# First-layer relative-time stage moved from the Pool engine to the Vector engine, with new landing counts and group-number loads

A Trainium2 kernel in raw Bass, reviewed for correctness before it was run.

## The reference

~~~python
import numpy as np
import jax
import jax.numpy as jnp
def _softmax(x, axis=-1):
    return jax.nn.softmax(x, axis=axis)
def _gelu(x):
    return jax.nn.gelu(x, approximate=True)
def _silu(x):
    return jax.nn.silu(x)
def _sigmoid(x):
    return jax.nn.sigmoid(x)
def _layernorm(x, axis=-1, eps=1e-05):
    m = jnp.mean(x, axis=axis, keepdims=True)
    v = jnp.var(x, axis=axis, keepdims=True)
    return (x - m) / jnp.sqrt(v + eps)
def _scatter_add(tgt, idx, src, axis=0):
    return tgt.at[idx].add(src)
def _segment_sum(src, seg, n):
    return jax.ops.segment_sum(src, seg, n)
kernel_name = 'mk_gnn_resnorm_d2_gnn_r8_0cd9f9'
def setup_inputs(seed: int=0):
    np.random.seed(seed)
    _w = jnp.asarray
    def _rec_inputs():
        import jax
        import jax.numpy as jnp
        _gk = jax.random.key(seed)
        x = -0.0003713 + 1 * jax.random.normal(jax.random.fold_in(_gk, 1), (12500, 128), jnp.float32)
        src = jax.random.randint(jax.random.fold_in(_gk, 2), (400000,), 0, 12500, jnp.int32)
        dst = jax.random.randint(jax.random.fold_in(_gk, 3), (400000,), 0, 12500, jnp.int32)
        _o = jnp.argsort(dst, stable=True)
        src = src[_o]
        dst = dst[_o]
        edge_attr_64 = 0.000135552 + 1.00015 * jax.random.normal(jax.random.fold_in(_gk, 12), (400000, 64), jnp.float32)
        edge_weight = jax.random.uniform(jax.random.fold_in(_gk, 14), (400000,), jnp.float32, 0.0, 999.998)
        node_vec = jax.random.uniform(jax.random.fold_in(_gk, 15), (12500,), jnp.float32, 0.0, 999.994)
        return (x, src, dst, edge_attr_64, edge_weight, node_vec)
    x, src, dst, edge_attr_64, edge_weight, node_vec = _rec_inputs()
    def _L0_gnn_setup():
        import jax, jax.numpy as jnp
        import numpy as np
        import math
        N = 12500
        E = 100000
        IN = 128
        OUT = 128
        MSG = 64
        TDIM = 32
        HEADS = 2
        CH = OUT // HEADS
        EDGE_DIM = MSG + TDIM
        key = jax.random.key(seed)
        ks = jax.random.split(key, 16)
        s = 1.0 / math.sqrt(IN)
        se = 1.0 / math.sqrt(EDGE_DIM)
        return {'x': jax.random.normal(ks[0], (N, IN), jnp.float32), 'last_update': jax.random.uniform(ks[1], (N,), jnp.float32, 0.0, 1000.0), 't': jax.random.uniform(ks[2], (E,), jnp.float32, 0.0, 1000.0), 'msg': jax.random.normal(ks[3], (E, MSG), jnp.float32), 'edge_index': jax.random.randint(ks[4], (2, E), 0, N, jnp.int32), 'time_w': jax.random.normal(ks[5], (TDIM,), jnp.float32), 'time_b': jax.random.normal(ks[6], (TDIM,), jnp.float32) * 0.1, 'Wq': jax.random.normal(ks[7], (IN, OUT), jnp.float32) * s, 'bq': jnp.zeros((OUT,), jnp.float32), 'Wk': jax.random.normal(ks[8], (IN, OUT), jnp.float32) * s, 'bk': jnp.zeros((OUT,), jnp.float32), 'Wv': jax.random.normal(ks[9], (IN, OUT), jnp.float32) * s, 'bv': jnp.zeros((OUT,), jnp.float32), 'We': jax.random.normal(ks[10], (EDGE_DIM, OUT), jnp.float32) * se, 'Wskip': jax.random.normal(ks[11], (IN, OUT), jnp.float32) * s, 'bskip': jnp.zeros((OUT,), jnp.float32)}
    _L0_gnn_all = _L0_gnn_setup()
    _L0_gnn_in = {k: v for k, v in _L0_gnn_all.items() if k in ('time_w', 'time_b', 'Wq', 'bq', 'Wk', 'bk', 'Wv', 'bv', 'We', 'Wskip', 'bskip')}
    del _L0_gnn_all
    def _L1_gnn_setup():
        import jax, jax.numpy as jnp
        import numpy as np
        N_NODES = 12500
        N_EDGES = 200000
        C_IN = 128
        C_OUT = 128
        key = jax.random.key(seed)
        k1, k2, k3, k4, k5, k6 = jax.random.split(key, 6)
        x = jax.random.normal(k1, (N_NODES, C_IN), dtype=jnp.float32)
        rows = jax.random.randint(k2, (N_EDGES,), 0, N_NODES, dtype=jnp.int32)
        cols = jax.random.randint(k3, (N_EDGES,), 0, N_NODES, dtype=jnp.int32)
        vals = jax.random.normal(k4, (N_EDGES,), dtype=jnp.float32)
        W = jax.random.normal(k5, (C_OUT, C_IN), dtype=jnp.float32) / np.sqrt(C_IN)
        b = jax.random.normal(k6, (C_OUT,), dtype=jnp.float32) * 0.01
        return {'x': x, 'rows': rows, 'cols': cols, 'vals': vals, 'W': W, 'b': b}
    _L1_gnn_all = _L1_gnn_setup()
    _L1_gnn_in = {k: v for k, v in _L1_gnn_all.items() if k in ('W', 'b')}
    del _L1_gnn_all
    return {'x': x, 'src': src, 'dst': dst, 'edge_attr_64': edge_attr_64, 'edge_weight': edge_weight, 'node_vec': node_vec, 'L0_gnn_time_w': _L0_gnn_in['time_w'], 'L0_gnn_time_b': _L0_gnn_in['time_b'], 'L0_gnn_Wq': _L0_gnn_in['Wq'], 'L0_gnn_bq': _L0_gnn_in['bq'], 'L0_gnn_Wk': _L0_gnn_in['Wk'], 'L0_gnn_bk': _L0_gnn_in['bk'], 'L0_gnn_Wv': _L0_gnn_in['Wv'], 'L0_gnn_bv': _L0_gnn_in['bv'], 'L0_gnn_We': _L0_gnn_in['We'], 'L0_gnn_Wskip': _L0_gnn_in['Wskip'], 'L0_gnn_bskip': _L0_gnn_in['bskip'], 'L1_gnn_W': _L1_gnn_in['W'], 'L1_gnn_b': _L1_gnn_in['b']}
def reference(x, src, dst, edge_attr_64, edge_weight, node_vec, L0_gnn_time_w, L0_gnn_time_b, L0_gnn_Wq, L0_gnn_bq, L0_gnn_Wk, L0_gnn_bk, L0_gnn_Wv, L0_gnn_bv, L0_gnn_We, L0_gnn_Wskip, L0_gnn_bskip, L1_gnn_W, L1_gnn_b):
    import jax
    import jax.numpy as jnp
    def _L0_gnn_ref(x, last_update, t, msg, edge_index, time_w, time_b, Wq, bq, Wk, bk, Wv, bv, We, Wskip, bskip):
        import jax, jax.numpy as jnp
        import numpy as np
        import math
        N = 12500
        E = 100000
        IN = 128
        OUT = 128
        MSG = 64
        TDIM = 32
        HEADS = 2
        CH = OUT // HEADS
        EDGE_DIM = MSG + TDIM
        src = edge_index[0]
        dst = edge_index[1]
        rel_t = last_update[src] - t
        rel_t_enc = jnp.cos(rel_t[:, None] * time_w[None, :] + time_b)
        edge_attr = jnp.concatenate([rel_t_enc, msg], axis=-1)
        q_all = x @ Wq + bq
        k_all = x @ Wk + bk
        v_all = x @ Wv + bv
        q = q_all[dst].reshape(-1, HEADS, CH)
        k = k_all[src].reshape(-1, HEADS, CH)
        v = v_all[src].reshape(-1, HEADS, CH)
        e = (edge_attr @ We).reshape(-1, HEADS, CH)
        k = k + e
        alpha = jnp.sum(q * k, axis=-1) / math.sqrt(CH)
        m = jax.ops.segment_max(alpha, dst, num_segments=N)
        m = jnp.where(jnp.isfinite(m), m, 0.0)
        ex = jnp.exp(alpha - m[dst])
        denom = jax.ops.segment_sum(ex, dst, num_segments=N)
        a = ex / (denom[dst] + 1e-16)
        out_e = (v + e) * a[:, :, None]
        out = jax.ops.segment_sum(out_e.reshape(-1, HEADS * CH), dst, num_segments=N)
        out = out + x @ Wskip + bskip
        return out
    def _L1_gnn_ref(x, rows, cols, vals, W, b):
        import jax, jax.numpy as jnp
        import numpy as np
        N_NODES = 12500
        N_EDGES = 200000
        C_IN = 128
        C_OUT = 128
        gathered = vals[:, None] * x[cols]
        agg = jax.ops.segment_sum(gathered, rows, num_segments=N_NODES)
        return jnp.einsum('nc,oc->no', agg, W) + b
    edge_index = jnp.stack([src, dst])
    x = _layernorm(x + _L0_gnn_ref(x, node_vec, edge_weight, edge_attr_64, edge_index, L0_gnn_time_w, L0_gnn_time_b, L0_gnn_Wq, L0_gnn_bq, L0_gnn_Wk, L0_gnn_bk, L0_gnn_Wv, L0_gnn_bv, L0_gnn_We, L0_gnn_Wskip, L0_gnn_bskip), axis=-1)
    x = _layernorm(x + _L1_gnn_ref(x, src, dst, edge_weight, L1_gnn_W, L1_gnn_b), axis=-1)
    return x
_drawn_inputs = setup_inputs
def setup_inputs(seed=0):
    import zlib
    import numpy as np
    out = dict(_drawn_inputs(seed))
    spreads = {'L0_gnn_bq': (0.0, 0.1),
     'L0_gnn_bk': (0.0, 0.8),
     'L0_gnn_bv': (0.0, 0.1),
     'L0_gnn_bskip': (0.0, 0.1)}
    factors = {'L0_gnn_time_b': 3.594, 'L1_gnn_b': 8.0}
    for name, (base, spread) in spreads.items():
        noise = np.random.default_rng([zlib.crc32(name.encode()), seed]).standard_normal(out[name].shape)
        drawn = base * np.exp(spread * noise) if base else spread * noise
        out[name] = jnp.asarray(drawn.astype(out[name].dtype))
    for name, factor in factors.items():
        out[name] = (out[name] * factor).astype(out[name].dtype)
    return out
~~~

## The kernel before

This version passed the check below.

Parts that the change does not touch are left out, as marked.

~~~python
from contextlib import ExitStack
import numpy as np
import concourse.bass as bass
from concourse import mybir
F32 = mybir.dt.float32
I32 = mybir.dt.int32
BF16 = mybir.dt.bfloat16
ALU = mybir.AluOpType
ACT = mybir.ActivationFunctionType
AX = mybir.AxisListType
P = 128
G = 4
UNROLL0, UNROLL1 = 16, 8
ROUND = 8
BATCH = 2
BIG = 1e30
MAGIC = 12582912.0
FAR = 2.0 ** 100
PI = float(np.pi)
SEGMENT = 3
PI_BELOW = float(np.nextafter(np.float32(PI), np.float32(0)))
def turns_of(begin, per, loops, tiles, blocks):
# ... lines 23 to 31 left out
def build(nc, x, src, dst, attr, weight, node_vec, time_w, time_b, Wq, bq, Wk, bk, Wv, bv, We, Wskip, bskip, W1, b1, out):
    N, C = x.shape
    E, MSG = attr.shape
    TD = time_w.shape[0]
    HEADS, CH = 2, C // 2
    KV = 2 * C + 1
    NB = -(-N // P)
    NPAD = NB * P
    TAIL = N - (NB - 1) * P
    TILES = E // P
    ST = -(-TILES // G)
    STEPS = -(-(ST + NB - 1) // UNROLL0) * UNROLL0
    STEPS1 = -(-(TILES + NB - 1) // (G * UNROLL1)) * UNROLL1
    GROUPS = STEPS - NB + 1
    GROUPS0 = -(-GROUPS // UNROLL0) * UNROLL0
    ROWS = ROUND * 2
    PAIRS = STEPS1 * G
    BEGIN = 26
    PER = SEGMENT * UNROLL1
    TURNS = turns_of(BEGIN, PER, STEPS1 // UNROLL1, TILES, NB)
    NT_R = len(TURNS)
    SEGS = TURNS[-1][2] + TURNS[-1][3]
    ENDS = BEGIN + -(-SEGS // PER)
    CHUNK = G * UNROLL1
    NCHUNKS = STEPS1 // UNROLL1 + 2
    RING1, MT, SEG_OH = 4, 12, 2
    LOADED = 32 * (STEPS // 8)
    BINS = 112
    COLS = -(-max(GROUPS * G, PAIRS - NB + 1, -(-TILES // 8) * 8) // 8) * 8
    NT = TILES // P
    TREST = TILES - NT * P
    HB = CH + 1
    FB = 7
# ... lines 65 to 67 left out
    with ctx:
        def sb(name, shape, dt=F32):
            return ctx.enter_context(nc.sbuf_tensor(name, shape, dt))
        def sem(name):
            return ctx.enter_context(nc.semaphore(name))
        def sems(name, n):
            return [sem(f"{name}{i}") for i in range(n)]
        q_d = nc.dram_tensor("q_scratch", (NPAD, C), F32).ap()
        kv_d = nc.dram_tensor("kv_scratch", (NPAD, KV), F32).ap()
        xs_d = nc.dram_tensor("xskip_scratch", (NPAD, C), F32).ap()
        TRASH = (TILES + 1) * P
        msg_d = nc.dram_tensor("message_scratch", (TRASH + RING1 * G * P, C + 1), F32).ap()
        msg_pairs = msg_d.rearrange("(r a) c -> r a c", a=2)
        blk_d = nc.dram_tensor("block_scratch", ((PAIRS + CHUNK) * P,), BF16).ap()
        tables_d = nc.dram_tensor("tables_scratch", (P, CHUNK * NCHUNKS, 4), F32).ap()
        walk_d = nc.dram_tensor("walk_scratch", (STEPS, 4), I32).ap()
        nodes_d = nc.dram_tensor("nodes_scratch", (1 + GROUPS * G * P,), F32).ap()
# ... lines 85 to 105 left out
        VS = 2 * ROUND
        QS = 4
# ... lines 108 to 127 left out
        WALK = 4
# ... lines 129 to 135 left out
        KS = 8
# ... lines 137 to 176 left out
        RING_T = 8 * CHUNK
# ... lines 178 to 214 left out
        RAW = (NT + 1) * P
# ... lines 216 to 218 left out
        NODE = 4 * C + 1
        node_row = kv_flat[:, 8 * C:8 * C + 2 * FB * NODE].rearrange("p (k j c) -> p k j c", k=2, j=FB)
        node_x = feat_flat[:, 0:2 * FB * C].rearrange("p (k j c) -> p k j c", k=2, j=FB)
        THIST = -(-TILES // 8) * 8
        h_lo, h_hi = raw[:, 0, 0:THIST], raw[:, 2, 0:THIST]
        h_oh = [[raw[:, 1, 1472 * k + a:1472 * k + b].bitcast(BF16).rearrange("p (t n) -> p t n", t=P) for a, b in ((0, 1024), (1024, 1472))] for k in range(2)]
        hist_room = [0]
        def hist(n, of):
            hist_room[0] += n
            return raw[:, of, (hist_room[0] - n) % RAW:(hist_room[0] - n) % RAW + n]
        RB = NT_R * BINS
        h_diag = hist(NT_R * 56, 0).rearrange("p (r t h) -> p r t h", t=8, h=7)
# ... lines 231 to 248 left out
        banks = [ctx.enter_context(nc.psum_tensor(f"bank{i}", [P, 512], F32)) for i in range(8)]
        alphaT_ps = banks[0][0:ROWS, :]
        featT_ps = banks[1][0:TD + MSG, :]
        e_ps, q_ps = banks[2:4], banks[4:6]
        agg_ps = [banks[6 + j][:, 0:HEADS * HB] for j in range(2)]
        irow_ps, one_ps = banks[7][:, 0:P], banks[7][0:NB, P:P + 1]
        RANKS = SEGMENT * P
        mT_ps, small_ps = banks[0][:, 0:G * ROWS], banks[0][:, 128:128 + 4 * ROWS]
        s_iota, s_const, s_load, s_ident = sem("s_iota"), sem("s_const"), sem("s_load"), sem("s_ident")
        s_const2 = sem("s_const2")
        s_w1t, s_w1c = sem("s_w1t"), sem("s_w1c")
        s_tl = sem("s_tl")
        s_tc, s_tp, s_tw = sem("s_tc"), sem("s_tp"), sem("s_tw")
        s_last, s_cmp, s_walk, s_tab = sem("s_last"), sem("s_cmp"), sem("s_walk"), sem("s_tab")
        s_lut, s_luc = sem("s_lut"), sem("s_luc")
        s_xin, s_xlast = sems("s_xin", 2), sem("s_xlast")
        s_xt, s_xtc, s_proj, s_node, s_xsk = sem("s_xt"), sem("s_xtc"), sem("s_proj"), sem("s_node"), sem("s_xsk")
        s_nout = sems("s_nout", 2)
        s_tdump, s_ndump, s_took, s_gather = sem("s_tdump"), sem("s_ndump"), sems("s_took", ROUND), sems("s_gather", KS)
        s_msg, s_q, s_bc, s_drow = sems("s_msg", KS), sems("s_q", QS), sems("s_bc", QS), sem("s_drow")
        s_oh, s_oht, s_rel0, s_pen, s_gap = sem("s_oh"), sem("s_oht"), sem("s_rel0"), sem("s_pen"), sem("s_gap")
        s_rel, s_arg, s_ang, s_enc, s_feat, s_featc = sem("s_rel"), sem("s_arg"), sem("s_ang"), sem("s_enc"), sem("s_feat"), sem("s_featc")
        s_e, s_qg, s_prod, s_alpha, s_kve = sem("s_e"), sem("s_qg"), sem("s_prod"), sem("s_alpha"), sem("s_kve")
        s_alt, s_fwd, s_bwd, s_small, s_smallc = sem("s_alt"), sem("s_fwd"), sem("s_bwd"), sem("s_small"), sem("s_smallc")
        s_run, s_col, s_new, s_newt, s_shift = sem("s_run"), sem("s_col"), sem("s_new"), sem("s_newt"), sem("s_shift")
        s_drop, s_dropx, s_first, s_keep = sem("s_drop"), sem("s_dropx"), sem("s_first"), sem("s_keep")
        s_ex, s_wv, s_agg, s_acc = sem("s_ex"), sem("s_wv"), sem("s_agg"), sem("s_acc")
        s_wdump, s_steps = sem("s_wdump"), sem("s_steps")
        s_far = sem("s_far")
        s_hist, s_hoh, s_hmm = sem("s_hist"), sem("s_hoh"), sem("s_hmm")
        H_CHUNKS = -(-THIST // P)
        s_fin = sems("s_fin", 2)
        s_f = sems("s_f", 2)
        s_fsq = sem("s_fsq")
# ... lines 283 to 297 left out
        N_LOADS = 15
        F_PARTS = 7
        HALF = (range(0, 4), range(4, FB))
        PIECE = 8
        NDUMPS = 2 + -(-NT // PIECE) + 1
        ANG = 3
        FG = NB // FB
        def wait(eng, s, value):
            if not isinstance(value, int) or value > 0:
                eng.wait_ge(s, value)
        class Step:
            def __init__(self, i, k, unroll=UNROLL0):
                self.i, self.k, self.unroll = i + k // unroll, k % unroll, unroll
                self.s = unroll * self.i + self.k
            def before(self, n):
                return self.s - n + 1
            def batch(self):
                return self.unroll // BATCH * self.i + self.k // BATCH
            def round(self):
                return self.unroll // ROUND * self.i + self.k // ROUND
            def use(self, slots):
                return self.unroll // slots * self.i + self.k // slots + 1
        LOOPS, LOOPS1 = STEPS // UNROLL0, STEPS1 // UNROLL1
# ... lines 321 to 324 left out
        def encodings(st):
            k = st.k % KS
            return feat[:, k:k + BATCH, :, 0:TD].rearrange("p s g c -> p (s g) c")
        def at(i, k, *stages, steps=STEPS, unroll=UNROLL0):
            for stage_of, ahead in stages:
                if exists(Step(i, k + ahead, unroll), steps):
# ... lines 331 to 373 left out
        class Segment:
# ... lines 375 to 380 left out
            def slot(self, n):
                return self.b % n
            def use(self, slots):
                return PER // slots * (self.i - BEGIN) + self.b // slots + 1
            def before(self, n):
# ... lines 386 to 399 left out
        WALK_BANKS = [banks[b] for b in (0, 1, 3, 4, 5, 6, 7)]
        assert len(chunks(TILES - 1)) <= len(WALK_BANKS) and len(chunks(PAIRS)) <= len(WALK_BANKS)
        def node_rounds(eng, body):
# ... lines 403 to 405 left out
            body(FG // 2 - 1)
        def groups_stage(engine, into, st, n):
            if exists(st, STEPS):
                found = nc.values_load_multi_w_load_instructions(grp1_i[0:1, bass.ds(st.s, n)], engines=(engine,), min_val=1, max_val=GROUPS,
                                                                 skip_runtime_bounds_check_because="the table holds numbers of groups")[1]
                for j in range(n):
                    into[st.k + j] = found[j]
        def place_of(group):
            return within((group + (KS - 1)) & (KS - 1), KS - 1)
        def values(engine, row, st, most):
# ... lines 416 to 434 left out
        def _(sp):
# ... lines 436 to 448 left out
            for row, v in ((wrow, time_w), (brow, time_b)):
                sp.dma_start(row[:, :], v.rearrange("(a d) -> a d", a=1).to_broadcast([P, TD])).then_inc(s_load, 16)
            sp.dma_start(W1n[:, :], W1).then_inc(s_load, 16)
            sp.dma_start(b1b[:, :], b1.rearrange("(a c) -> a c", a=1).to_broadcast([P, C])).then_inc(s_load, 16)
# ... lines 453 to 507 left out
            def parity(i):
                return i & 1 if isinstance(i, int) else within(sp.compute_val(i & 1), 1)
            def took_load(st, grp, half, landed=0, formed=0):
                wait(sp, s_took[st.k], landed)
                if st.k == 0:
                    wait(sp, s_rel0, formed)
# ... lines 514 to 516 left out
                sp.dma_start(took[:, bass.ds(slot, 1), :, :].rearrange("p s g a -> p (s g) a"),
                             tables_d[:, bass.ds(grp * G, G), :]).then_inc(s_took[st.k], 16)
            def step_load(st, half, other, landed, formed, freed, rows, walked):
                k, r, n = st.k, st.k % QS, 2 * st.k
                follows = exists(SpStep(st.i + 1, 0), STEPS)
# ... lines 522 to 529 left out
                wait(sp, s_feat, st.before(KS))
                sp.dma_start(feat[:, k, 0, TD:TD + MSG], attr[bass.ds(row, P), :]).then_inc(s_msg[k], 16)
                sp.dma_start(feat[:, k, 1:G, TD:TD + MSG],
                             attr[P:E, :][bass.ds(rest, (G - 1) * P), :].rearrange("(g p) c -> p g c", p=P)).then_inc(s_msg[k], 16)
# ... lines 534 to 542 left out
                if k == ROUND - 1 and follows:
                    sp.wait_ge(s_steps, walked)
                sp.dma_start(drow[n:n + 2, bass.ds(half, 1), :].rearrange("p k e -> p (k e)"), from_prev).then_inc(s_drow, 16)
            def step_loads(i):
                half, other = parity(i), parity(i + 1)
# ... lines 548 to 564 left out
            def chunk_load(m):
# ... lines 566 to 568 left out
                if not isinstance(m, int) or m > 1:
                    sp.wait_ge(s_posw, UNROLL1 * (m - 1) + 1)
                sp.dma_start(ring_t[:, bass.ds(at, CHUNK), :], tables_d[:, bass.ds(m * CHUNK, CHUNK), :]).then_inc(s_chunk, 16)
            def row_load(st):
                wait(sp, s_inblk, st.before(KS))
# ... lines 574 to 598 left out
            ROWS_AHEAD = 12
# ... lines 600 to 632 left out
                         as_blocks(f_out[1])[:, 0:FB - 1, :]).then_inc(s_gout[1], 16)
            sp.dma_start(out[N - TAIL:N, :], as_blocks(f_out[1])[0:TAIL, FB - 1, :]).then_inc(s_gout[1], 16)
            sp.wait_ge(s_gout[0], 16 * (FG // 2))
            sp.wait_ge(s_gout[1], 16 * (FG // 2) + 16)
        @block.gpsimd
        def _(pool):
            pool.iota(icol_i[:, :], pattern=[[0, 1]], base=0, channel_multiplier=1).then_inc(s_iota, 1)
            pool.iota(istep_i[:, :], pattern=[[1, STEPS]], base=0, channel_multiplier=0).then_inc(s_iota, 1)
            for k in range(2):
                pool.wait_ge(s_nout[k], 48 * (FG // 2))
            def rows_load(r, half):
                if not isinstance(r, int) or r > 1:
                    pool.wait_ge(s_rel, ROUND * (r - 1))
                pool.dma_start(group_rows[:, half, :, :], tables_d[:, bass.ds(r * (ROUND * G), ROUND * G), :]).then_inc(s_rows0[half], 16)
            free = {}
            def gather_stage(gr):
                k, half = gr.k % KS, gr.k // ROUND
                if k == 0:
                    pool.wait_ge(s_rows0[half], 16 * (gr.i + 1))
                    if not isinstance(gr.s, int) or gr.s >= KS:
                        _, free[0] = nc.values_load_multi_w_load_instructions(after_i[0:1, bass.ds(gr.s - KS, KS)], engines=(mybir.EngineType.Pool,), min_val=1, max_val=STEPS,
                                                                              skip_runtime_bounds_check_because="the table holds counts of steps")
                if free:
                    pool.wait_ge(s_kve, free[0][k] & 1023)
                pool.nop(nofuse=True)
                for g in range(G):
                    pool.indirect_dma_start(kv[:, k, g, :], None, kv_d,
                                            bass.IndirectOffsetOnAxis(ap=group_rows[:, half, k * G + g, 0:1].bitcast(I32), axis=0)).then_inc(s_gather[k], 16)
            def arg_stage(gr):
                k, half = gr.k % KS, gr.k // ROUND
                for j in range(BATCH):
                    pool.wait_ge(s_gather[k + j], 16 * G * (UNROLL0 // KS * gr.i + gr.k // KS + 1))
                pool.tensor_tensor(rel[:, k * G:(k + BATCH) * G].rearrange("p (s g) -> p s g", g=G), kv[:, k:k + BATCH, :, 2 * C],
                                   group_rows[:, half, k * G:(k + BATCH) * G, 2].rearrange("p (s g) -> p s g", g=G), ALU.subtract).then_inc(s_rel, BATCH)
            def gathers(i):
                for k in range(UNROLL0):
                    gather_stage(Step(i, k))
                    if k % BATCH == 0 and (k or not isinstance(i, int) or i):
                        arg_stage(Step(i, k - BATCH))
                    if k == BATCH and (not isinstance(i, int) or i):
                        rows_load(2 * i + 1, 1)
                    if k == ROUND + BATCH and (not isinstance(i, int) or i < GROUPS0 // UNROLL0 - 1):
                        rows_load(2 * i + 2, 0)
            pool.wait_ge(s_tdump, 16)
            pool.wait_ge(s_zero, 16 * (4 + -(-NT // PIECE)))
            pool.wait_ge(s_tab, 2)
            rows_load(0, 0)
            rows_load(1, 1)
            rounds(pool, gathers, GROUPS0 // UNROLL0)
            arg_stage(Step(GROUPS0 // UNROLL0 - 1, UNROLL0 - BATCH))
            pool.wait_ge(s_acc, STEPS)
            pool.iota(ipair_i, pattern=[[P, PAIRS]], base=0, channel_multiplier=0).then_inc(s_pair, 1)
            pool.wait_ge(s_pair, 1)
            pool.tensor_copy(ipair, ipair_i).then_inc(s_pair, 1)
            pool.wait_ge(s_pair, 2)
            pool.memset(acc1[:, :], 0.0).then_inc(s_acc1, 1)
            pool.wait_ge(s_acc1, 1)
            pool.wait_ge(s_base1, 1)
            pool.tensor_scalar(place1_i, base1[64:65, :], HEADS * HB / P, None, ALU.mult).then_inc(s_pair, 1)
            pool.wait_ge(s_pair, 3)
            pool.wait_ge(s_left, 2)
            pool.tensor_tensor(ipair[0:1, :], ipair[0:1, :], base1[0:1, :], ALU.subtract).then_inc(s_pair, 1)
            pool.wait_ge(s_pair, 4)
            pool.tensor_scalar(col1_i, ipair[0:1, :], 1.0 / P, None, ALU.mult).then_inc(s_tab1, 1)
            def scatters(i):
                for k in range(UNROLL1):
                    st = Step1(i, k)
                    pool.wait_ge(s_rows, st.s + 1)
                    pool.wait_ge(s_idx1, st.s + 1)
                    pool.nop(nofuse=True)
                    for g in range(G):
                        pool.indirect_dma_start(msg_d, bass.IndirectOffsetOnAxis(ap=idx[:, k, g:g + 1], axis=0),
# ... lines 705 to 707 left out
        def _(pe):
# ... lines 709 to 725 left out
            for j in range(2):
                w = GROUPS0 // 2
                pe.matmul(banks[6 + j][:, 0:w], ones[0:NB - 1, :], late_row[0:NB - 1, STEPS + j * w:STEPS + (j + 1) * w], start=True, stop=True).then_inc(s_last, 1)
            pe.wait_ge(s_load, 16 * N_LOADS)
# ... lines 730 to 767 left out
            def feat_stage(st):
                k = st.k % KS
                pe.wait_ge(s_msg[k], 32 * st.use(KS))
                pe.wait_ge(s_enc, st.batch() + 1)
                wait(pe, s_featc, st.s)
# ... lines 773 to 781 left out
            def q_stage(st):
                r = st.k % QS
                pe.wait_ge(s_q[r], 16 * st.use(QS))
                pe.wait_ge(s_oht, st.s + 1)
                wait(pe, s_prod, st.before(2))
# ... lines 787 to 902 left out
        def _(act):
            act.wait_ge(s_const, 2)
            def table_round(j, k, n):
                act.wait_ge(s_tp, j + 1)
                found = banks[k][:, 0:3 * P].rearrange("p (a t) -> p t a", a=3)[:, 0:n, :]
                here = tables[:, bass.ds(j * P, n), :]
                act.activation(here[:, :, 0].bitcast(I32), found[:, :, 0], ACT.Copy)
                act.activation(here[:, :, 3], found[:, :, 0], ACT.Copy)
                op = act.activation(here[:, :, 1:3], found[:, :, 1:3], ACT.Copy)
                op.then_inc(s_tw, 1)
            table_rounds(act, table_round)
            act.wait_ge(s_lut, 1)
            act.activation(lu_t, banks[2][:, 0:NB], ACT.Copy).then_inc(s_luc, 1)
            act.wait_ge(s_w1t, 1)
            act.activation(W1T[:, :], banks[5][:, 0:C], ACT.Copy).then_inc(s_w1c, 1)
            def turned(i):
                for n in range(2 * FB):
                    b = 2 * FB * i + n
                    act.wait_ge(s_xt, b + 1)
                    wait(act, s_proj, b - 1)
                    act.activation(xT[:, n % 2, :], banks[n % 2][:, 0:P], ACT.Copy).then_inc(s_xtc, 1)
            node_rounds(act, turned)
            def weigh_stage(st):
# ... lines 926 to 929 left out
                for g in range(G):
                    for h in range(HEADS):
                        op = act.activation(wv[:, st.k % 2, g, h, :], vR[:, st.k, g, h, :], ACT.Copy,
                                            scale=weights[:, st.k // ROUND, g, st.k % ROUND, h:h + 1])
                op.then_inc(s_wv, 1)
            def featc_stage(st):
                act.wait_ge(s_feat, st.s + 1)
                wait(act, s_e, st.before(2))
                act.activation(featT[:, st.k % 2, :], featT_ps, ACT.Copy).then_inc(s_featc, 1)
            def sine_stage(st):
                act.wait_ge(s_ang, ANG * (st.batch() + 1))
                enc = encodings(st)
                act.activation(enc, enc, ACT.Sin, bias=zero[:, :], scale=-2.0 * PI_BELOW).then_inc(s_enc, 1)
            EDGES, group1 = {0: 7, 7: 8, 15: 1}, {}
            def arg_stage(st):
                k = st.k % KS
                act.wait_ge(s_rel, group1[st.k] & 1023)
                wait(act, s_feat, st.before(KS))
                of = rel[:, bass.ds(place_of(group1[st.k]) * G, G)]
                for g in range(G):
                    op = act.activation(feat[:, k, g, 0:TD], wrow[:, :], ACT.Copy, scale=of[:, g:g + 1])
                op.then_inc(s_arg, 1)
            def gap_stage(st):
                n, par = st.round(), st.k // ROUND
                act.wait_ge(s_drow, 16 * ROUND * (n + 1))
                wait(act, s_new, n)
                wait(act, s_small, n)
                act.activation(gap, drow[:, par, 1:G * P + 1], ACT.Identity, scale=-1.0, bias=drow[:, par, 0:1]).then_inc(s_gap, 1)
            def smallc_stage(st):
                n = st.round()
                act.wait_ge(s_small, n + 1)
                wait(act, s_first, n)
                act.activation(small[:, :, :].rearrange("p a r -> p (a r)"), small_ps, ACT.Copy).then_inc(s_smallc, 1)
            def exp_stage(st):
                n = st.round()
                act.wait_ge(s_shift, n + 1)
                wait(act, s_wv, ROUND * (n - 1))
                act.activation(weights[:, st.k // ROUND, :, :, :].rearrange("p g s h -> p (g s h)"), shifted[:, :], ACT.Exp, bias=zero[:, :]).then_inc(s_ex, 1)
            def dropx_stage(st):
                n = st.round()
                act.wait_ge(s_drop, n + 1)
                wait(act, s_keep, 3 * n)
                act.activation(drop[:, :], drop[:, :], ACT.Exp, bias=zero[:, :]).then_inc(s_dropx, 1)
            def body(i):
                for k in range(UNROLL0):
                    if k in EDGES:
                        groups_stage(mybir.EngineType.Activation, group1, Step(i, k + 17), EDGES[k])
                    sines = [(sine_stage, 16)] if k % BATCH == 0 else []
                    gaps = [(gap_stage, 7)] if first_of(k, 7, ROUND) else []
                    smalls = [(smallc_stage, 5)] if first_of(k, 5, ROUND) else []
                    exps = [(exp_stage, 3), (dropx_stage, 3)] if first_of(k, 3, ROUND) else []
                    at(i, k, (arg_stage, 17), (featc_stage, 15), (weigh_stage, 2), *sines, *gaps, *exps, *smalls)
            act.wait_ge(s_const2, 1)
            act.wait_ge(s_load, 16 * N_LOADS)
            pipeline(act, body)
            def root0(i, k):
                act.wait_ge(s_f[k], F_PARTS * (i + 1) - 1)
                act.activation(std[:, k, :], mv[:, k, :, 1], ACT.Sqrt, bias=eps[:, :]).then_inc(s_fsq, 1)
            def close0(i):
# ... lines 989 to 992 left out
            for bank, (lo, hi) in zip(WALK_BANKS, chunks(PAIRS)):
                op = act.activation(base1[:, lo:hi], bank[:, 0:hi - lo], ACT.Copy, scale=float(P))
            op.then_inc(s_base1, 1)
            with act.Fori(1, FG // 2) as i:
                close0(i)
            act.wait_ge(s_pblk, len(chunks(PAIRS)) + len(chunks(SEGS)))
            for bank, (lo, hi) in zip(WALK_BANKS, chunks(SEGS)):
                op = act.activation(seg_base[:, lo:hi], bank[:, 0:hi - lo], ACT.Copy, scale=float(-P))
            op.then_inc(s_base1, 1)
            def take1(st):
                cols = values(mybir.EngineType.Activation, col1_i, st, COLS - 1)
                act.wait_ge(s_posw, st.s + 1)
                wait(act, s_idx1, st.before(KS))
                for g in range(G):
                    at = within(cols[g] & (RING_T - 1), RING_T - 1)
                    op = act.activation(taken[:, st.k, g, :], ring_t[:, bass.ds(at, 1), :].rearrange("p t a -> p (t a)"), ACT.Copy)
                op.then_inc(s_take1, 1)
            def rows_out(st):
                act.wait_ge(s_sum, st.s + 1)
                wait(act, s_scat[st.k % RING1], 16 * G * (st.use(RING1) - 1))
                for g in range(G):
                    act.activation(sum_ring[:, st.k % RING1, g, 0:C], banks[2 + st.k % 2][:, g * P:(g + 1) * P], ACT.Copy, scale=taken[:, st.k, g, 2:3])
                act.activation(sum_ring[:, st.k % RING1, :, C], taken[:, st.k, :, 3], ACT.Copy).then_inc(s_rows, 1)
            def off_stage(st):
                act.wait_ge(s_rel1, st.s + 1)
# ... lines 1018 to 1036 left out
        def _(dve):
# ... lines 1038 to 1110 left out
            dve.tensor_copy(walk_all[:, :, 3], base_was[0:1, :])
            dve.tensor_tensor(istep[:, :], istep[:, :], base_was[:, :], ALU.subtract).then_inc(s_cmp, 1)
            dve.wait_ge(s_cmp, 6)
            dve.tensor_scalar(grp1_i, istep[64:65, :], 1.0, None, ALU.add)
# ... lines 1115 to 1142 left out
            dve.tensor_scalar(at_pair[:, :], before1[:, :], icol[:, 0:1], float(P), ALU.add, ALU.mult)
            def halves(out, step, at):
                dve.wait_ge(s_hist, at)
                dve.tensor_scalar(out, out, MAGIC, None, ALU.add).then_inc(s_hist, 1)
                dve.wait_ge(s_hist, at + 1)
                dve.tensor_scalar(out, out, MAGIC, None, ALU.subtract).then_inc(s_hist, 1)
            dve.wait_ge(s_zero, 16 * (4 + -(-NT // PIECE)))
            dve.tensor_scalar(h_lo, srcf_t[:, 0:THIST], 1.0 / P, -(P - 1) / (2.0 * P), ALU.mult, ALU.add).then_inc(s_hist, 1)
# ... lines 1151 to 1193 left out
            dve.wait_ge(s_hist, 18)
            dve.tensor_tensor(h_ex, h_col, h_own, ALU.subtract).then_inc(s_hist, 1)
            dve.wait_ge(s_hist, 19)
            dve.tensor_tensor(h_ex[:, 1:NT_R], h_ex[:, 1:NT_R], h_col[:, 0:NT_R - 1], ALU.subtract).then_inc(s_hist, 1)
            dve.wait_ge(s_hist, 20)
            for r, (first, _, _, _) in enumerate(TURNS):
# ... lines 1200 to 1215 left out
            def angle(n):
                def stage_of(st):
# ... lines 1218 to 1220 left out
                        dve.wait_ge(s_ang, done + n)
                    else:
                        dve.wait_ge(s_arg, st.s + BATCH)
                    if n == 0:
                        op = dve.tensor_tensor(a, a, brow[:, :].unsqueeze(1).to_broadcast([P, BATCH * G, TD]), ALU.add)
                    elif n == 1:
                        wait(dve, s_ang, done)
                        op = dve.tensor_scalar(t, a, MAGIC, None, ALU.add)
                    else:
                        op = dve.scalar_tensor_tensor(out=a, in0=t, scalar=MAGIC, in1=a, op0=ALU.subtract, op1=ALU.subtract)
                    op.then_inc(s_ang, 1)
                return stage_of
            def here_of(st):
                return kv_flat[:, bass.ds(place_of(group1[st.k]) * (G * KV), G * KV)].rearrange("p (g c) -> p g c", c=KV)
            def ve_stage(st):
                wait(dve, s_wv, st.before(VS))
                dve.wait_ge(s_e, st.s + 1)
                dve.tensor_tensor(vR[:, st.k, :, :, 0:CH], here_of(st)[:, :, C:2 * C].rearrange("p g (h c) -> p g h c", h=HEADS),
                                  e_ps[st.k % 2][:, :].rearrange("p (g h c) -> p g h c", g=G, h=HEADS), ALU.add)
            def ke_stage(st):
                wait(dve, s_prod, st.before(2))
                dve.tensor_tensor(kR[:, st.k % 2, :, :], here_of(st)[:, :, 0:C],
                                  e_ps[st.k % 2][:, :].rearrange("p (g c) -> p g c", g=G), ALU.add).then_inc(s_kve, 1)
            def onehotT_stage(st):
                r = st.k % QS
                dve.wait_ge(s_bc[r], 16 * st.use(QS))
                wait(dve, s_qg, st.before(QS))
                dve.tensor_scalar(ohT[:, r, :], node_row_of[:, r, :], node_of[:, bass.ds(st.s, 1)], None, ALU.is_equal).then_inc(s_oht, 1)
# ... lines 1249 to 1259 left out
            def rel0_stage(st):
                par = st.k // ROUND
                for j in range(ROUND):
                    dve.wait_ge(s_took[j], 16 * st.use(ROUND))
                wait(dve, s_oh, ROUND * (st.round() - 1))
                dve.tensor_tensor(rel0[:, par, :, :], took[:, st.k:st.k + ROUND, :, 1],
                                  base_of[:, bass.ds(st.s, ROUND)].unsqueeze(2).to_broadcast([P, ROUND, G]), ALU.subtract).then_inc(s_rel0, 1)
            def onehot_stage(st):
                dve.wait_ge(s_rel0, st.round() + 1)
                wait(dve, s_agg, st.before(QS))
                dve.tensor_tensor(oh[:, st.k % QS, :, :], irow[:, :].unsqueeze(1).to_broadcast([P, G, P]),
                                  rel0[:, st.k // ROUND, st.k % ROUND, :].unsqueeze(2).to_broadcast([P, G, P]), ALU.is_equal).then_inc(s_oh, 1)
            def pen_stage(st):
# ... lines 1273 to 1275 left out
                wait(dve, s_small, n)
                dve.tensor_tensor(pen[:, 0:G * P], drow[:, par, 0:G * P], drow[:, par, 1:G * P + 1], ALU.subtract).then_inc(s_pen, 1)
            def forward_stage(st):
                n = st.round()
                dve.wait_ge(s_alt, n + 1)
# ... lines 1281 to 1328 left out
            def shift_stage(st):
                n = st.round()
                dve.wait_ge(s_newt, n + 1)
                wait(dve, s_ex, n)
                dve.tensor_tensor(shifted[:, :], alpha[:, st.k // ROUND, :, :, :].rearrange("p g s h -> p (g s h)"), mT_ps, ALU.subtract).then_inc(s_shift, 1)
            def keep_part(j):
                def stage_of(st):
                    n, par = st.round(), st.k // ROUND
                    if j == 0:
                        dve.wait_ge(s_dropx, n + 1)
                        op = dve.tensor_scalar(drop[:, :], drop[:, :], 1.0, 1.0, ALU.min, ALU.subtract)
                    elif j == 1:
                        dve.wait_ge(s_keep, 3 * n + 1)
# ... lines 1342 to 1349 left out
            def sum_stage(st):
                k, n = st.k, HEADS * (st.k % ROUND)
                blk = blocks[k]
                dve.wait_ge(s_agg, st.s + 1)
                dve.wait_ge(s_keep, 3 * (st.round() + 1))
                wait(dve, s_acc, st.s)
                for h in range(HEADS):
                    here = acc[:, bass.ds(blk * (HEADS * HB) + h * HB, HB)]
                    op = dve.scalar_tensor_tensor(out=here, in0=here, scalar=keep[:, k // ROUND, n + h:n + h + 1], in1=agg_ps[k % 2][:, h * HB:(h + 1) * HB],
                                                  op0=ALU.mult, op1=ALU.add)
                op.then_inc(s_acc, 1)
            blocks = {}
            EDGES, group1 = {0: 2, 2: 8, 10: 6}, {}
            def block_stage(st):
                blocks[st.k] = several(mybir.EngineType.DVE, blk_i[0:1, bass.ds(st.s, 1)], NB - 1)[0]
            def body(i):
                for k in range(UNROLL0):
                    if k in EDGES:
                        groups_stage(mybir.EngineType.DVE, group1, Step(i, k + 14), EDGES[k])
                    turn = [[(angle(n), 16)] if k % BATCH == 0 else [] for n in range(ANG)]
                    def once(ahead, *stages):
                        return [(stage_of, ahead) for stage_of in stages] if first_of(k, ahead, ROUND) else []
                    at(i, k, (onehot_stage, 2), (ve_stage, 14), (ke_stage, 14), *turn[0], (block_stage, 0), *once(5, forward_stage),
                       (onehotT_stage, 15), *turn[1], *once(5, backward_stage), (product_stage, 13), *turn[2], *once(4, run_stage, first_stage),
                       *once(11, rel0_stage), *once(4, col_stage, drop_stage), (alpha_stage, 13), *once(4, new_stage), *once(3, shift_stage),
                       (sum_stage, 0), *once(8, pen_stage), *once(2, keep_part(0), keep_part(1), keep_part(2)))
            pipeline(dve, body)
            dve.wait_ge(s_acc, STEPS)
            def close0(i):
                for k in range(2):
                    dve.tensor_scalar(den[:, k, :], sums_of(2 * i + k)[:, :, CH], 1e-16, None, ALU.add).then_inc(s_f[k], 1)
                for k in range(2):
                    dve.wait_ge(s_f[k], F_PARTS * i + 1)
                    dve.reciprocal(rden[:, k, :], den[:, k, :]).then_inc(s_f[k], 1)
                for k in range(2):
# ... lines 1385 to 1396 left out
                for k in range(2):
                    dve.wait_ge(s_f[k], F_PARTS * i + 5)
                    dve.nop(nofuse=True)
                    for j in range(FB):
                        op = dve.bn_aggr(mv[:, k, j, :], stats[:, k, j, :])
# ... lines 1402 to 1405 left out
                for k in range(2):
                    dve.wait_ge(s_f[k], F_PARTS * i + 7)
                    for j in range(FB):
                        op = dve.tensor_scalar(h_of(2 * i + k)[:, j, :], as_blocks(f_y[k])[:, j, :], mv[:, k, j, 0:1], rstd[:, k, j:j + 1],
                                               ALU.subtract, ALU.mult)
                    op.then_inc(s_fdone, 1)
            def sums_of(g):
# ... lines 1413 to 1421 left out
            def in_blk_stage(st):
                dve.wait_ge(s_msg[st.k], LOADED + 16 * st.use(KS))
                wait(dve, s_pos, st.before(2))
                dve.tensor_scalar(in_blk[0:NB, st.k % 2, :], blk_row[0:NB, st.k, :], icol[0:NB, 0:1], None, ALU.is_equal).then_inc(s_inblk, 1)
# ... lines 1426 to 1444 left out
            def posw_stage(st):
# ... lines 1446 to 1448 left out
                dve.tensor_copy(ring_t[:, bass.ds(ring_of(st), G), 0], banks[4 + st.k % 2][:, RANKS:RANKS + G]).then_inc(s_posw, 1)
            def rel_stage(st):
                dve.wait_ge(s_take1, st.s + 1)
                dve.tensor_tensor(rel1[:, st.k, :], taken[:, st.k, :, 1], base1[:, bass.ds(G * st.s, G)], ALU.subtract).then_inc(s_rel1, 1)
            def onehot1_stage(st):
                dve.wait_ge(s_srow, st.s + 1)
# ... lines 1455 to 1462 left out
            def place_stage(st):
                dve.wait_ge(s_pick, st.s + 1)
                wait(dve, s_scat[st.k % RING1], 16 * G * (st.use(RING1) - 2))
                dve.tensor_tensor(idx[:, st.k, :], taken[:, st.k, :, 0], pick1[:, st.k % 2, :], ALU.max).then_inc(s_idx1, 1)
            seg_blk = {}
# ... lines 1468 to 1470 left out
            def seg_rels(sg):
                b = sg.slot(MT)
                dve.wait_ge(s_seg[b // SEGMENT], 16 * SEGMENT * sg.use(MT))
                wait(dve, s_soh, sg.n - 1)
                dve.tensor_tensor(seg_rel[:, sg.half, :, :], mt[:, b:b + SEGMENT, :, C],
# ... lines 1476 to 1482 left out
            def seg_add(sg):
# ... lines 1484 to 1486 left out
                wait(dve, s_sadd, sg.q)
                dve.tensor_tensor(here, here, banks[4 + sg.half][:, b * P:(b + 1) * P], ALU.add).then_inc(s_sadd, 1)
            def body1(i, pairs, segs):
                for k in range(UNROLL1):
# ... lines 1491 to 1564 left out
_INS = ['x', 'src', 'dst', 'edge_attr_64', 'edge_weight', 'node_vec', 'L0_gnn_time_w', 'L0_gnn_time_b', 'L0_gnn_Wq', 'L0_gnn_bq',
        'L0_gnn_Wk', 'L0_gnn_bk', 'L0_gnn_Wv', 'L0_gnn_bv', 'L0_gnn_We', 'L0_gnn_Wskip', 'L0_gnn_bskip', 'L1_gnn_W', 'L1_gnn_b']
def kernel(**inputs):
# ... lines 1568 to 1573 left out
    for name in _INS:
        a = _np.ascontiguousarray(inputs[name])
        arrays[f"in_{name}_dram"] = a
        args.append(nc.dram_tensor(f"in_{name}_dram", a.shape, _mybir.dt.from_np(a.dtype), kind="ExternalInput").ap())
    out = nc.dram_tensor("out_dram", inputs["x"].shape, _mybir.dt.float32, kind="ExternalOutput").ap()
# ... lines 1579 to 1582 left out
~~~

## The change

The subtraction `last_update[src] - t` leaves Pool, which then issues gathers and reports through the new semaphore `s_land` that a pair of groups has landed. The Vector engine forms `rel` once per step, eighteen steps ahead, from the gathered `kv` slot and the weight column already held in `took`. ScalarE's `arg_stage` can then read `rel` at a fixed slot, so it needs no group numbers in registers. The Vector engine's group-number loads move from fourteen to eighteen steps ahead to serve the new stage.

~~~diff
--- before.py
+++ after.py
@@ -266,8 +266,9 @@
         s_nout = sems("s_nout", 2)
         s_tdump, s_ndump, s_took, s_gather = sem("s_tdump"), sem("s_ndump"), sems("s_took", ROUND), sems("s_gather", KS)
         s_msg, s_q, s_bc, s_drow = sems("s_msg", KS), sems("s_q", QS), sems("s_bc", QS), sem("s_drow")
         s_oh, s_oht, s_rel0, s_pen, s_gap = sem("s_oh"), sem("s_oht"), sem("s_rel0"), sem("s_pen"), sem("s_gap")
+        s_land = sem("s_land")
         s_rel, s_arg, s_ang, s_enc, s_feat, s_featc = sem("s_rel"), sem("s_arg"), sem("s_ang"), sem("s_enc"), sem("s_feat"), sem("s_featc")
         s_e, s_qg, s_prod, s_alpha, s_kve = sem("s_e"), sem("s_qg"), sem("s_prod"), sem("s_alpha"), sem("s_kve")
         s_alt, s_fwd, s_bwd, s_small, s_smallc = sem("s_alt"), sem("s_fwd"), sem("s_bwd"), sem("s_small"), sem("s_smallc")
         s_run, s_col, s_new, s_newt, s_shift = sem("s_run"), sem("s_col"), sem("s_new"), sem("s_newt"), sem("s_shift")
@@ -641,9 +642,9 @@
             for k in range(2):
                 pool.wait_ge(s_nout[k], 48 * (FG // 2))
             def rows_load(r, half):
                 if not isinstance(r, int) or r > 1:
-                    pool.wait_ge(s_rel, ROUND * (r - 1))
+                    pool.wait_ge(s_land, ROUND * (r - 1))
                 pool.dma_start(group_rows[:, half, :, :], tables_d[:, bass.ds(r * (ROUND * G), ROUND * G), :]).then_inc(s_rows0[half], 16)
             free = {}
             def gather_stage(gr):
                 k, half = gr.k % KS, gr.k // ROUND
@@ -657,19 +658,18 @@
                 pool.nop(nofuse=True)
                 for g in range(G):
                     pool.indirect_dma_start(kv[:, k, g, :], None, kv_d,
                                             bass.IndirectOffsetOnAxis(ap=group_rows[:, half, k * G + g, 0:1].bitcast(I32), axis=0)).then_inc(s_gather[k], 16)
-            def arg_stage(gr):
-                k, half = gr.k % KS, gr.k // ROUND
+            def landed_stage(gr):
+                k = gr.k % KS
                 for j in range(BATCH):
                     pool.wait_ge(s_gather[k + j], 16 * G * (UNROLL0 // KS * gr.i + gr.k // KS + 1))
-                pool.tensor_tensor(rel[:, k * G:(k + BATCH) * G].rearrange("p (s g) -> p s g", g=G), kv[:, k:k + BATCH, :, 2 * C],
-                                   group_rows[:, half, k * G:(k + BATCH) * G, 2].rearrange("p (s g) -> p s g", g=G), ALU.subtract).then_inc(s_rel, BATCH)
+                pool.nop(nofuse=True).then_inc(s_land, BATCH)
             def gathers(i):
                 for k in range(UNROLL0):
                     gather_stage(Step(i, k))
                     if k % BATCH == 0 and (k or not isinstance(i, int) or i):
-                        arg_stage(Step(i, k - BATCH))
+                        landed_stage(Step(i, k - BATCH))
                     if k == BATCH and (not isinstance(i, int) or i):
                         rows_load(2 * i + 1, 1)
                     if k == ROUND + BATCH and (not isinstance(i, int) or i < GROUPS0 // UNROLL0 - 1):
                         rows_load(2 * i + 2, 0)
@@ -678,9 +678,9 @@
             pool.wait_ge(s_tab, 2)
             rows_load(0, 0)
             rows_load(1, 1)
             rounds(pool, gathers, GROUPS0 // UNROLL0)
-            arg_stage(Step(GROUPS0 // UNROLL0 - 1, UNROLL0 - BATCH))
+            landed_stage(Step(GROUPS0 // UNROLL0 - 1, UNROLL0 - BATCH))
             pool.wait_ge(s_acc, STEPS)
             pool.iota(ipair_i, pattern=[[P, PAIRS]], base=0, channel_multiplier=0).then_inc(s_pair, 1)
             pool.wait_ge(s_pair, 1)
             pool.tensor_copy(ipair, ipair_i).then_inc(s_pair, 1)
@@ -939,16 +939,14 @@
             def sine_stage(st):
                 act.wait_ge(s_ang, ANG * (st.batch() + 1))
                 enc = encodings(st)
                 act.activation(enc, enc, ACT.Sin, bias=zero[:, :], scale=-2.0 * PI_BELOW).then_inc(s_enc, 1)
-            EDGES, group1 = {0: 7, 7: 8, 15: 1}, {}
             def arg_stage(st):
                 k = st.k % KS
-                act.wait_ge(s_rel, group1[st.k] & 1023)
+                act.wait_ge(s_rel, st.s + 1)
                 wait(act, s_feat, st.before(KS))
-                of = rel[:, bass.ds(place_of(group1[st.k]) * G, G)]
                 for g in range(G):
-                    op = act.activation(feat[:, k, g, 0:TD], wrow[:, :], ACT.Copy, scale=of[:, g:g + 1])
+                    op = act.activation(feat[:, k, g, 0:TD], wrow[:, :], ACT.Copy, scale=rel[:, k * G + g:k * G + g + 1])
                 op.then_inc(s_arg, 1)
             def gap_stage(st):
                 n, par = st.round(), st.k // ROUND
                 act.wait_ge(s_drow, 16 * ROUND * (n + 1))
@@ -971,10 +969,8 @@
                 wait(act, s_keep, 3 * n)
                 act.activation(drop[:, :], drop[:, :], ACT.Exp, bias=zero[:, :]).then_inc(s_dropx, 1)
             def body(i):
                 for k in range(UNROLL0):
-                    if k in EDGES:
-                        groups_stage(mybir.EngineType.Activation, group1, Step(i, k + 17), EDGES[k])
                     sines = [(sine_stage, 16)] if k % BATCH == 0 else []
                     gaps = [(gap_stage, 7)] if first_of(k, 7, ROUND) else []
                     smalls = [(smallc_stage, 5)] if first_of(k, 5, ROUND) else []
                     exps = [(exp_stage, 3), (dropx_stage, 3)] if first_of(k, 3, ROUND) else []
@@ -1229,8 +1225,14 @@
                     else:
                         op = dve.scalar_tensor_tensor(out=a, in0=t, scalar=MAGIC, in1=a, op0=ALU.subtract, op1=ALU.subtract)
                     op.then_inc(s_ang, 1)
                 return stage_of
+            def rel_stage(st):
+                k = st.k % KS
+                dve.wait_ge(s_land, group1[st.k] & 1023)
+                dve.wait_ge(s_took[k], 16 * st.use(ROUND))
+                wait(dve, s_arg, st.before(KS))
+                dve.tensor_tensor(rel[:, k * G:(k + 1) * G], here_of(st)[:, :, 2 * C], took[:, st.k, :, 2], ALU.subtract).then_inc(s_rel, 1)
             def here_of(st):
                 return kv_flat[:, bass.ds(place_of(group1[st.k]) * (G * KV), G * KV)].rearrange("p (g c) -> p g c", c=KV)
             def ve_stage(st):
                 wait(dve, s_wv, st.before(VS))
@@ -1358,19 +1360,19 @@
                     op = dve.scalar_tensor_tensor(out=here, in0=here, scalar=keep[:, k // ROUND, n + h:n + h + 1], in1=agg_ps[k % 2][:, h * HB:(h + 1) * HB],
                                                   op0=ALU.mult, op1=ALU.add)
                 op.then_inc(s_acc, 1)
             blocks = {}
-            EDGES, group1 = {0: 2, 2: 8, 10: 6}, {}
+            EDGES, group1 = {0: 6, 6: 8, 14: 2}, {}
             def block_stage(st):
                 blocks[st.k] = several(mybir.EngineType.DVE, blk_i[0:1, bass.ds(st.s, 1)], NB - 1)[0]
             def body(i):
                 for k in range(UNROLL0):
                     if k in EDGES:
-                        groups_stage(mybir.EngineType.DVE, group1, Step(i, k + 14), EDGES[k])
+                        groups_stage(mybir.EngineType.DVE, group1, Step(i, k + 18), EDGES[k])
                     turn = [[(angle(n), 16)] if k % BATCH == 0 else [] for n in range(ANG)]
                     def once(ahead, *stages):
                         return [(stage_of, ahead) for stage_of in stages] if first_of(k, ahead, ROUND) else []
-                    at(i, k, (onehot_stage, 2), (ve_stage, 14), (ke_stage, 14), *turn[0], (block_stage, 0), *once(5, forward_stage),
+                    at(i, k, (onehot_stage, 2), (rel_stage, 18), (ve_stage, 14), (ke_stage, 14), *turn[0], (block_stage, 0), *once(5, forward_stage),
                        (onehotT_stage, 15), *turn[1], *once(5, backward_stage), (product_stage, 13), *turn[2], *once(4, run_stage, first_stage),
                        *once(11, rel0_stage), *once(4, col_stage, drop_stage), (alpha_stage, 13), *once(4, new_stage), *once(3, shift_stage),
                        (sum_stage, 0), *once(8, pen_stage), *once(2, keep_part(0), keep_part(1), keep_part(2)))
             pipeline(dve, body)
~~~

## The check

The check is the build for the chip, then a run in the instruction-level simulator with its race detector on. The run must end, and the outputs must be finite and agree with the reference within bounds. The ways it can end:

A. it passes
B. a data race: two accesses to the same memory (SBUF, PSUM or DRAM) that nothing orders, a PSUM bank conflict among them
C. a semaphore race: a wait that different increments can meet, or an increment or clear that is not ordered with a wait and can change what the wait sees
D. deadlock or hang: instructions wait on each other for ever, whether the build finds the cycle, the simulator stops, or the run times out
E. NaN or inf turns up in an output or on the way
F. wrong values: finite, but they differ from the reference by more than the check allows
G. a read of memory that was never written or still holds another tile's data, or an access out of bounds
H. the build refuses the kernel: no space, an operand or instruction that the hardware rules do not allow, or a check of the builder such as low-precision accumulation
I. the chip stops the program with an error

## The review, before the run

**Group numbers on the Vector engine (least trusted).** `groups_stage` puts run-time loaded values into the Python dict `group1`.

- Before, `{0: 2, 2: 8, 10: 6}` with `k + 14` loaded keys 14–15, 0–7 and 8–13. `ve_stage` and `ke_stage`, also 14 ahead, used every key in the trip that loaded it. The odd split at k = 0 has no other visible purpose. ScalarE's old `{0: 7, 7: 8, 15: 1}` followed the same rule.
- Now `{0: 6, 6: 8, 14: 2}` with `k + 18` loads keys 2–7 at k = 0, 8–15 at k = 6 and 0–1 at k = 14. `rel_stage` at 18 ahead fits this exactly.
- `(ve_stage, 14), (ke_stage, 14)` still call `here_of`. At k = 0, 1, 2, 3 they want keys 14, 15, 0, 1, which this trip loads only at k = 6 and k = 14.

In a run-time loop the body is built once. At k = 0..3 the dict still holds the values loaded by the unrolled trip before the loop. The body's later loads return new values and do not refresh those. The first loop trip is right; every later one uses an old group number for four of its sixteen steps. The `KS - 1` mask keeps the slot in range, so nothing faults on an address.

**What the stale slot holds.** STEPS is 880 and GROUPS 783, so a trip of 16 steps advances about 14.2 groups.

- Relative to the true group g, the stale slot is that of g+2 one trip later, about g+4 after two, and g+5 or g+6 after three (−42 or −43 mod 8).
- Vector has acquired `s_land` only to the group of the step four ahead, about g+4, perhaps one more by pairing.
- For offsets 6 and 7 the slot is either being gathered for a later group or holds one already released. Pool's `pool.wait_ge(s_kve, free[0][k] & 1023)` counts the old group's last true step, not this stray read.
- Nothing then orders the Vector read against the indirect DMA write into `kv`. Offsets 1–4 give landed but wrong rows, so the values would be wrong too. The race should be reported during the run, before outputs are compared.

**Checked and found safe.**

- `s_land`: each nop follows both `s_gather` waits and adds 2. The total is 784 against a largest wait of 783.
- `rows_load`: `ROUND * (r - 1)` covers all gathers of the half being overwritten. At k = 2, 16i+2 is reported against 16i needed; at k = 10, 16i+10 against 16i+8.
- `rel`: eight slots. Vector waits `s_arg` for step s−8, and ScalarE waits `s_rel >= st.s + 1`.
- `took` reuse: SP waits on `s_rel0`. The last `rel_stage` of round n (step 8n+7) runs at Vector time 8n−11, ahead of `rel0_stage` in the same list, so that increment covers it.
- `took` arrival: `16 * st.use(ROUND)` matches one DMA per round on each semaphore. `rel0_stage` already needed step t+18 at its latest.
- Deadlock: `rel` of step s+18 may need the gather of group g'+2 issued, hence group g'−6 released. With g' at most four above the group of step s+14, that group's `ke_stage` is already done.
- Trip range: ScalarE's 17 ahead already reached i+2 through `pipeline`, so 18 adds no new case.
- Shapes: all three `rel_stage` operands are [128, 4] fp32. The later second `def rel_stage` binds only after `pipeline(dve, body)` has run.
- Extra live registers on Vector are a small build risk.

Chances: A 7%, B 59%, C 2%, D 4%, E 2%, F 19%, G 2%, H 4%, I 1%.

Forecast: B

## The result

The version failed with a data race.

~~~text
RaceCondition: Single-core race (core 0)
READ(kv) without proper synchronization with prior op WRITE(kv) that updates s_gather3 to 592, but this READ only waited on s_gather3 >= 576. The prior op is SDMA packets on SWDGE queue 0 (qPoolDynamic) engines 0,1,2,3,4,5,6,7,8,9,10,11,12,13,14,15 (#311 on engine 0).
Prior Instruction I-3616 :  PL DMACopy out=[dt.float32@kv_set+3084:[[8224, 128], [1, 257]]] in=[dt.float32@kv_scratch_set:[[257, 12544], [1, 257]], dt.int32@arena_set+12320:[[12672, 128], [1, 1]], R[Pool_last_index_3614]] queue=qPoolDynamic mode=Copy oob_is_err=True cce_op=AluOpType.bypass single_packet=False ant_dge_precooked=False  update:S[s_gather3]+=16
Current Instruction I-17830 : DVE TensorTensor out=[dt.float32@arena_set+7280:[[12672, 128], [65, 8], [1, 64]]] in=[dt.float32@kv_set:R[DVE_tmp_17835][[8224, 128], [257, 4], [1, 128]], dt.float32@bank2_set:[[512, 128], [1, 512]]] op=AluOpType.add 
~~~

## The repair

A later version passed the same check. Against the failing version:

~~~diff
--- before.py
+++ after.py
@@ -1222,32 +1222,32 @@
                     elif n == 1:
                         wait(dve, s_ang, done)
                         op = dve.tensor_scalar(t, a, MAGIC, None, ALU.add)
                     else:
                         op = dve.scalar_tensor_tensor(out=a, in0=t, scalar=MAGIC, in1=a, op0=ALU.subtract, op1=ALU.subtract)
                     op.then_inc(s_ang, 1)
                 return stage_of
             def rel_stage(st):
                 k = st.k % KS
-                dve.wait_ge(s_land, group1[st.k] & 1023)
+                dve.wait_ge(s_land, group2[st.k] & 1023)
                 dve.wait_ge(s_took[k], 16 * st.use(ROUND))
                 wait(dve, s_arg, st.before(KS))
-                dve.tensor_tensor(rel[:, k * G:(k + 1) * G], here_of(st)[:, :, 2 * C], took[:, st.k, :, 2], ALU.subtract).then_inc(s_rel, 1)
-            def here_of(st):
-                return kv_flat[:, bass.ds(place_of(group1[st.k]) * (G * KV), G * KV)].rearrange("p (g c) -> p g c", c=KV)
+                dve.tensor_tensor(rel[:, k * G:(k + 1) * G], here_of(st, group2)[:, :, 2 * C], took[:, st.k, :, 2], ALU.subtract).then_inc(s_rel, 1)
+            def here_of(st, groups):
+                return kv_flat[:, bass.ds(place_of(groups[st.k]) * (G * KV), G * KV)].rearrange("p (g c) -> p g c", c=KV)
             def ve_stage(st):
                 wait(dve, s_wv, st.before(VS))
                 dve.wait_ge(s_e, st.s + 1)
-                dve.tensor_tensor(vR[:, st.k, :, :, 0:CH], here_of(st)[:, :, C:2 * C].rearrange("p g (h c) -> p g h c", h=HEADS),
+                dve.tensor_tensor(vR[:, st.k, :, :, 0:CH], here_of(st, group1)[:, :, C:2 * C].rearrange("p g (h c) -> p g h c", h=HEADS),
                                   e_ps[st.k % 2][:, :].rearrange("p (g h c) -> p g h c", g=G, h=HEADS), ALU.add)
             def ke_stage(st):
                 wait(dve, s_prod, st.before(2))
-                dve.tensor_tensor(kR[:, st.k % 2, :, :], here_of(st)[:, :, 0:C],
+                dve.tensor_tensor(kR[:, st.k % 2, :, :], here_of(st, group1)[:, :, 0:C],
                                   e_ps[st.k % 2][:, :].rearrange("p (g c) -> p g c", g=G), ALU.add).then_inc(s_kve, 1)
             def onehotT_stage(st):
                 r = st.k % QS
                 dve.wait_ge(s_bc[r], 16 * st.use(QS))
                 wait(dve, s_qg, st.before(QS))
                 dve.tensor_scalar(ohT[:, r, :], node_row_of[:, r, :], node_of[:, bass.ds(st.s, 1)], None, ALU.is_equal).then_inc(s_oht, 1)
             def product_stage(st):
                 dve.wait_ge(s_qg, st.s + 1)
                 dve.wait_ge(s_kve, st.s + 1)
@@ -1355,25 +1355,28 @@
                 dve.wait_ge(s_agg, st.s + 1)
                 dve.wait_ge(s_keep, 3 * (st.round() + 1))
                 wait(dve, s_acc, st.s)
                 for h in range(HEADS):
                     here = acc[:, bass.ds(blk * (HEADS * HB) + h * HB, HB)]
                     op = dve.scalar_tensor_tensor(out=here, in0=here, scalar=keep[:, k // ROUND, n + h:n + h + 1], in1=agg_ps[k % 2][:, h * HB:(h + 1) * HB],
                                                   op0=ALU.mult, op1=ALU.add)
                 op.then_inc(s_acc, 1)
             blocks = {}
-            EDGES, group1 = {0: 6, 6: 8, 14: 2}, {}
+            EDGES, group1 = {0: 2, 2: 8, 10: 6}, {}
+            EDGES2, group2 = {0: 6, 6: 8, 14: 2}, {}
             def block_stage(st):
                 blocks[st.k] = several(mybir.EngineType.DVE, blk_i[0:1, bass.ds(st.s, 1)], NB - 1)[0]
             def body(i):
                 for k in range(UNROLL0):
                     if k in EDGES:
-                        groups_stage(mybir.EngineType.DVE, group1, Step(i, k + 18), EDGES[k])
+                        groups_stage(mybir.EngineType.DVE, group1, Step(i, k + 14), EDGES[k])
+                    if k in EDGES2:
+                        groups_stage(mybir.EngineType.DVE, group2, Step(i, k + 18), EDGES2[k])
                     turn = [[(angle(n), 16)] if k % BATCH == 0 else [] for n in range(ANG)]
                     def once(ahead, *stages):
                         return [(stage_of, ahead) for stage_of in stages] if first_of(k, ahead, ROUND) else []
                     at(i, k, (onehot_stage, 2), (rel_stage, 18), (ve_stage, 14), (ke_stage, 14), *turn[0], (block_stage, 0), *once(5, forward_stage),
                        (onehotT_stage, 15), *turn[1], *once(5, backward_stage), (product_stage, 13), *turn[2], *once(4, run_stage, first_stage),
                        *once(11, rel0_stage), *once(4, col_stage, drop_stage), (alpha_stage, 13), *once(4, new_stage), *once(3, shift_stage),
                        (sum_stage, 0), *once(8, pen_stage), *once(2, keep_part(0), keep_part(1), keep_part(2)))
             pipeline(dve, body)
             dve.wait_ge(s_acc, STEPS)
~~~

## Why

**The fault.** `group1` was filled 14 steps ahead for stages that read it 14 steps ahead. The change fills it 18 steps ahead with `EDGES, group1 = {0: 6, 6: 8, 14: 2}, {}`, but leaves `(ve_stage, 14), (ke_stage, 14)` reading it through `here_of`.

At k = 0, 1, 2, 3 those two stages use keys 14, 15, 0, 1. The same trip loads those keys only at k = 6 and k = 14. A loop body is built once, so these four places keep the values loaded by the unrolled trip before the loop. The first loop trip finds them right. Every later trip of the loop uses the slot number of an old group.

**Decoding the message.** The reader adds `kv` to `bank2_set` and writes rows of stride 65 (`HB`), so it is `ve_stage` with even `st.k`. One `vR` slot is 4·2·65 = 520 elements, and 7280 = 14·520. That is key 14 if `vR` starts the arena; its allocation is in left-out lines.

The writer's offset is 3084 = 3·1028, which is slot 3, g = 0. Each group adds 64 to `s_gather3`. So 576 means nine groups have landed in that slot (3, 11, …, 67, counted from 0), and 592 is the first gather of the tenth, group 75.

**A count that fits.** Assume trip 0 is the last trip unrolled before the loop and each block has its mean of about 7.97 groups, so one group repeats roughly every nine steps.

- Trip 0 loads key 14 for step 30, which is group 27, slot 3.
- Trip 1 uses it correctly.
- In trip 2 (step 46, group 41) slot 3 holds group 43, already landed. In trip 3 (step 62, group 55 or 56, since a block ends about there) it holds group 59, already landed. Both are wrong rows, but ordered.
- In trip 4 the step is 78 and its true group is 70. `rel_stage` has just run for step 82, group 73, so Vector has waited for `s_land >= 74`. That covers group 67 in slot 3 but not group 75.
- Group 67 was released after its last true step, about step 75, so Pool may already be gathering group 75 into the slot being read.

In the printed code Vector does not wait on `s_gather3` itself. The 576 reaches it through `s_land`.

**The repair.** It restores `{0: 2, 2: 8, 10: 6}` with `k + 14` for `group1`, and adds `EDGES2`/`group2` loaded at `k + 18`. `rel_stage` takes `group2`; `ve_stage` and `ke_stage` take `group1` through the new argument of `here_of`. Each dict is again loaded in the trip and at the distance at which it is read, so the slot read is the slot that `s_land` covers and that `s_kve` protects.

This cures the fault: the address is right, and the wrong rows go with the race. The argument of `here_of` only carries the choice. `landed_stage`, `s_land` and the waits of `rel_stage` for `took` and `s_arg` stay as they were and passed, so they were not the cause.

**Not settled.** `pipeline` and the real block boundaries are not printed, so trip 4 is the count that fits, not a reading of the log. How far the values would have been off was not run.

## On a chip

It would do harm on a chip too: by the code, four of every sixteen steps in the later loop trips read the slot of an old group number, which mostly holds another group's K and V rows, whether or not a gather is in flight. Where one is, the read can take partly written data, since the Trainium skill's page "DMA: Bandwidth & Descriptors" says data is known to have landed only at the full semaphore count. No run on a chip is shown.

## The review in hindsight

The review forecast B and named the cause. The deciding step was to compare the distance at which `group1` is loaded with the distance at which each reader uses it: "At k = 0, 1, 2, 3 they want keys 14, 15, 0, 1, which this trip loads only at k = 6 and k = 14." It then used the fact that the loop body is built once.

One step is loose. The review lets Vector be covered to "about g+4, perhaps one more by pairing", calls offsets 1–4 landed and 6 and 7 unordered, and leaves 5 open. The count that fits the message has offset 5: group 75 against group 70. A repeated group between steps 78 and 82 brings the cover down to group 73. The review's "about g+4 after two" agrees with the count, which gives g+4 or g+3 by where the block ends near step 62. The conclusion is unchanged, and the wrong but ordered rows it predicted for small offsets also come out of the count.

## What to carry to other kernels

When values loaded at run time are kept in a Python dict across an unrolled loop body, list every reader of the dict with its distance ahead, and check that each key is loaded, for the very step the reader wants, earlier in the same trip than it is read. Moving the load earlier for a new reader can break the old readers whose keys wrap round the trip. Give readers at different distances separate tables. A stale slot number stays in range behind its mask, so no out-of-bounds access gives it away; look for a race or for wrong rows.
